# A change to a kernel

A Trainium2 kernel in raw Bass. Each change is traced through the code before it is run; then its result is given, and at the end why.

## The inputs

The reference program's inputs, by name, type and shape:

~~~text
x: float32 [100000, 64]
src: int32 [25000]
dst: int32 [25000]
edge_attr_32: float32 [25000, 32]
L0_gnn_W1: float32 [64, 128]
L0_gnn_b1: float32 [128]
L0_gnn_W2: float32 [128, 64]
L0_gnn_b2: float32 [64]
L1_gnn_W1: float32 [5, 64, 128]
L1_gnn_b1: float32 [5, 128]
L1_gnn_W2: float32 [5, 128, 64]
L1_gnn_b2: float32 [5, 64]
L1_gnn_We1: float32 [5, 32, 64]
L1_gnn_be1: float32 [5, 64]
L1_gnn_We2: float32 [5, 64, 64]
L1_gnn_be2: float32 [5, 64]
L1_gnn_res_w: float32 [5]
L1_gnn_dot_scale: float32 [5]
L1_gnn_ln_g: float32 [5, 64]
L1_gnn_ln_b: float32 [5, 64]
~~~

## The kernel

This version passes the check below. Parts that the changes do not touch are left out, as marked.

~~~python
import concourse.bass as bass
from concourse import mybir
from contextlib import ExitStack, contextmanager
fp32 = mybir.dt.float32
i32 = mybir.dt.int32
ALU = mybir.AluOpType
ACT = mybir.ActivationFunctionType
AX = mybir.AxisListType
N = 100000
E = 25000
F = 64
HID = 128
EF = 32
L = 5
# ... lines 15 to 17 left out
P = 128
ET = 8
BE = ET * P
BODIES = -(-E // BE)
EP = BODIES * BE
# ... lines 23 to 29 left out
FULL = N // (P * NB)
TAIL = (N - FULL * P * NB) // NB
CP = 125
CHAIN = CP * NB
CC = CHAIN // 2
BN = P * NB
BLK = FULL + 1
PER = -(-BLK // BODIES)
# ... lines 38 to 40 left out
STEPS = L - 1
LEN = [k + k * (k + 1) // 2 for k in range(STEPS + 1)]
BASE = [sum(LEN[1:k]) for k in range(STEPS + 2)]
SLOT = [0] + [(j - 1) * (j + 2) // 2 for j in range(1, STEPS + 2)]
# ... lines 45 to 106 stand in the diff
    eng.sem_inc(passed, 1)
def over(ap, width):
    g = ap.shape[1]
    return ap.rearrange("p (g o) -> p g o", o=1).to_broadcast([ap.shape[0], g, width])
def norm_stats(nc, dve, t, s, b, of, g0, g1, np_=P):
    for g in range(g0, g1):
        last = nc.vector.bn_stats(t["st"][0:np_, g, :], of[0:np_, g, :])
# ... lines 114 to 124 left out
def norm_rstd(nc, act, t, s, b, G, epsc, np_=P):
# ... lines 126 to 128 left out
    nc.scalar.activation(t["rs"][0:np_, 0:G], t["ln"][0:np_, 0:G], ACT.Exp, scale=-0.5).then_inc(s["rstd"], 1)
NORM_SEMS = ("stats", "moms", "dsq", "var", "logv", "rstd", "centred")
# ... lines 131 to 135 left out
def gnn_kernel(nc, x, src, dst, ea, l0w1, l0b1, l0w2, l0b2, w1, b1, w2, b2, we1, be1, we2, be2,
               res_w, dot_scale, ln_g, ln_b, out):
    def dram(name, shape, dt):
        return nc.dram_tensor(name, shape, dt, kind="Internal").ap()
    agg_d = dram("agg_d", (N + 2 * P, F), fp32)
# ... lines 141 to 146 left out
    st_d = dram("st_d", (2 * BODIES * P, 2 * ET * F), fp32)
# ... lines 148 to 221 left out
def setup_edges(nc, v):
# ... lines 223 to 228 left out
    with semaphores(nc, "") as sem, ExitStack() as ctx:
# ... lines 230 to 264 left out
        passed = sem("pool_passed")
# ... lines 266 to 417 left out
def first_sums(nc, v):
# ... lines 419 to 429 left out
    with semaphores(nc, "fs_") as sem, ExitStack() as ctx:
# ... lines 431 to 441 left out
        at = v["ZEROS"] + PER * NB * F + BLK * NB * 6
        G = flags[:, at:at + 4 * ET * F].rearrange("p (w k f) -> p w k f", w=4, k=ET)
# ... lines 444 to 450 left out
        first = sb("fs_first", [P, ET])
# ... lines 452 to 456 left out
        at = v["ZEROS"] + PER * NB * F
# ... lines 458 to 487 left out
        ROUNDS = ((0, 3), (3, 6), (6, 8))
# ... lines 489 to 492 left out
        turned = sem("turned")
# ... lines 494 to 500 left out
        xs_in = [sem(f"xs_in{q}") for q in range(PER)]
        ns_var, ns_log = sem("ns_var"), sem("ns_log")
        e_out = [sem(f"e_out{l}") for l in range(L)]
        gathered = [v["pool_sem"](f"gathered{w}") for w in range(4)]
        one_added = [v["pool_sem"](f"one_added{k}") for k in range(ET)]
# ... lines 506 to 511 left out
        passed, pe_passed = sem("pool_passed"), sem("pe_passed")
# ... lines 513 to 521 left out
        scaled, prepared, pchain = sem("scaled"), sem("prepared"), sem("pchain")
# ... lines 523 to 660 left out
        def _(sp):
            for k in body_sems:
                sp.sem_inc(s[k], CREDIT)
            for h in (0, 1):
                lo, hi = h * EP // 2, (h + 1) * EP // 2
                for k, of, o in (("src", src_d, 1), ("cur", dst_d, 1), ("prv", dst_d, 0)):
                    sp.dma_start(raw[k][:, h, :], of[lo + o:hi + o].rearrange("(q j) -> q j", j=P)).then_inc(raw_in, 16)
            lo, hi = 2, EP // 2 + 2
# ... lines 669 to 686 left out
            def load_rows(b):
                for h in (0, 1):
                    sp.wait_ge(s[f"seen{h}"], b.prev)
                    for q, tile, n in node_tiles(b, h):
                        sp.dma_start(XS[0:n, q], x[bass.ds(tile * BN, n * NB), :].rearrange("(p g) f -> p g f", g=NB)).then_inc(xs_in[q], 16)
            def store_e(b):
                for l in range(L):
                    sp.wait_ge(s[f"e2_{l}"], b.now)
                    sp.dma_start(e_d[bass.ds(b.i + l * BODIES, 1)].rearrange("o p c -> (o p) c"), E2[:, l, :]).then_inc(e_out[l], 16)
            staged(sp, BODIES, (1, load), (0, load_rows), (0, store_e))
            sp.wait_ge(flags_out, 16)
            sp.wait_ge(agg_zeroed, 16 * CLEARS)
            for l in range(L):
                sp.wait_ge(e_out[l], 16 * (BODIES + 1))
        @block.gpsimd
        def _(pool):
# ... lines 703 to 706 left out
            def next_idx(b):
                pool.wait_ge(s["act_in"], b.oldest)
                nc.gpsimd.tensor_copy(gi[:, b.w, :], natd[:, bass.ds(b.i * ET, ET)]).then_inc(s["copied"], 1)
            def ready(b):
                wait_apart(pool, passed, (s["act_in"], b.oldest), (s["copied"], b.now))
            def ready_to_add(b):
                pool.wait_ge(agg_zeroed, 16 * CLEARS)
                wait_apart(pool, passed, (s["addrs"], b.now), (s["summed"], b.now))
            def add_one(k):
                def step(b):
                    pool.indirect_dma_start(out=agg_d, out_offset=bass.IndirectOffsetOnAxis(ap=addi[:, b.u, k:k + 1], axis=0),
                                            in_=sums[:, b.u, k, :], in_offset=None, compute_op=ALU.add).then_inc(one_added[k], 16)
                return step
            def gather_one(k):
                def step(b):
                    pool.indirect_dma_start(out=G[:, b.w, k, :], out_offset=None, in_=x,
                                            in_offset=bass.IndirectOffsetOnAxis(ap=gi[:, b.w, k:k + 1], axis=0),
                                            bounds_check=N - 1, oob_is_err=False).then_inc(gathered[b.w], 16)
# ... lines 725 to 731 stand in the diff
            steps = [(4, ready), (0, ready_to_add)]
            for k in range(0, ET, 2):
                steps += [(0, add_one(k)), (0, add_one(k + 1)), (4, gather_one(k)), (4, gather_one(k + 1)), (0, landed(k)), (0, landed(k + 1))]
            staged(pool, BODIES, *steps, (0, all_added), (5, next_idx))
        @block.scalar
        def _(act):
# ... lines 738 to 746 left out
            def rstd(b):
                norm_rstd(nc, act, t, s, b, ET, epsc)
            def e_first(l):
                def step(b):
                    act.wait_ge(s[f"e_up{l}"], b.now)
                    act.wait_ge(*first_free(b, l))
                    nc.scalar.activation(E1[:, l % 4, :], UP[l][:], ACT.Relu, bias=wall[:, l, BIAS_C + 1:BIAS_C + 2], scale=KEEP).then_inc(s[f"e1_{l}"], 1)
                return step
# ... lines 755 to 761 stand in the diff
                act.wait_ge(s["selected"], b.now)
                act.wait_ge(s["added"], b.older)
                nc.scalar.copy(sums[:, b.u].rearrange("p k f -> p (k f)"), PS[4][:]).then_inc(s["summed"], 1)
            staged(act, BODIES, (0, back), (1, eat_set), (1, e_first(0)), (1, e_first(1)), (1, e_first(2)), (1, e_first(3)), (1, rstd),
# ... lines 766 to 772 left out
        def _(dve):
# ... lines 774 to 788 left out
            link(nc.vector.scalar_tensor_tensor(rowf["last"][:], rowf["eq"][:], float(FAR), rowf["dst"][:], ALU.mult, ALU.add))
            nc.vector.memset(junk[:], 0.0).then_inc(dchain, 1)
            chain[0] += 1
            dve.wait_ge(turned, 1)
# ... lines 793 to 804 left out
            nc.vector.tensor_copy(keys[:, 0, 0:P], rowf["last"][:, 0, :])
# ... lines 806 to 842 left out
            dve.sem_inc(scaled, 1)
# ... lines 844 to 846 left out
            def front(b):
                nc.vector.tensor_copy(sc[:], srcf[:, bass.ds(b.i * ET, ET)]).then_inc(s["sc_set"], 1)
                dve.wait_ge(s["sc_set"], b.now)
                dve.wait_ge(src_in[b.u], b.in2())
                dve.wait_ge(s["selected"], b.prev)
# ... lines 852 to 857 left out
                nc.vector.tensor_scalar(okm[:], sc[:], float(N), None, ALU.is_lt).then_inc(s["oks"], 1)
# ... lines 859 to 867 left out
                nc.vector.scalar_tensor_tensor(first[:], cnt[:], 0.5, okm[:], ALU.is_lt, ALU.mult).then_inc(s["firsts"], 1)
                dve.wait_ge(s["firsts"], b.now)
                nc.vector.tensor_tensor(rel[:], away[:], first[:], ALU.mult).then_inc(s["rels"], 1)
# ... lines 871 to 877 stand in the diff
                    dve.drain()
                    dve.sem_inc(s[f"seen{h}"], 1)
                return step
            def front_add(b):
# ... lines 882 to 889 left out
                dve.wait_ge(s["rstd"], b.now)
                nc.vector.scalar_tensor_tensor(H[:], t["ctr"][:], 0.0, over(t["rs"][:], F), ALU.max, ALU.mult).then_inc(s["act_in"], 1)
            def passed_tiles(b):
                nc.vector.tensor_copy(sp_now[:], signed[:, bass.ds(b.i * ET, ET)]).then_inc(s["sp_set"], 1)
                dve.wait_ge(s["search2"], b.prev)
                nc.vector.tensor_scalar(over_a[:], srcbc[0:HT, b.u, :], from_a[:, 0:1], None, ALU.is_gt)
                nc.vector.tensor_scalar(over_b[:], srcbc[0:HT + 1, b.u, :], from_b[:, 0:1], None, ALU.is_gt).then_inc(s["over"], 1)
            def find(r):
                lo, hi = ROUNDS[r]
                def step(b):
                    got = FIND[r][:, 0:(hi - lo) * KC].rearrange("p (k c) -> p k c", c=KC)
                    dve.wait_ge(s["sp_set"], b.now)
                    dve.wait_ge(s[f"search{r}"], b.now)
                    for k in range(lo, hi):
                        last = nc.vector.scalar_tensor_tensor(hit[:, k, :], got[:, k - lo, 0:P], sp_now[:, k:k + 1], places[:], ALU.is_equal, ALU.mult)
                    last.then_inc(s[f"hits{r}"], 1)
                    nc.vector.tensor_copy(BA[:, bass.ds(b.i * ET + lo, hi - lo)], got[:, :, P]).then_inc(s[f"found{r}"], 1)
                    dve.wait_ge(s[f"hits{r}"], b.now)
                    nc.vector.tensor_reduce(WS[:, bass.ds(b.i * ET + lo, hi - lo)], hit[:, lo:hi, :], AX.X, ALU.add).then_inc(s[f"counted{r}"], 1)
# ... lines 909 to 911 left out
            dve.wait_ge(s["found2"], BODIES + CREDIT)
            for r in range(3):
                dve.wait_ge(s[f"counted{r}"], BODIES + CREDIT)
# ... lines 915 to 933 left out
        def _(pe):
# ... lines 935 to 971 left out
            def back(b):
# ... lines 973 to 980 left out
            def rows(l):
                return slice(l % 2 * F, (l % 2 + 1) * F)
            def e_up(ls):
                def step(b):
                    for l in ls:
                        pe.wait_ge(*up_free(b, l))
                    wait_apart(pe, pe_passed, (s["eat_set"], b.now))
                    for l in ls:
                        nc.tensor.matmul(UP[l][:], wall[rows(l), l, E1_C:E1_C + HID], eat[rows(l), b.u, :], start=True, stop=True).then_inc(s[f"e_up{l}"], 1)
                return step
            def e_down(ls):
                def step(b):
                    for l in ls:
                        pe.wait_ge(*down_free(b, l))
                    for l in ls:
                        nc.tensor.matmul(DOWN[l][:], wall[rows(l), l, ES_C:ES_C + HID], eat[rows(l), b.u, :], start=True, stop=False)
                    for l in ls:
                        pe.wait_ge(s[f"e1_{l}"], b.now)
                        nc.tensor.matmul(DOWN[l][:], wall[:, l, E2_C:E2_C + HID], E1[:, l % 4, :], start=False, stop=True).then_inc(s[f"e_down{l}"], 1)
                return step
            def search(r):
                lo, hi = ROUNDS[r]
                def step(b):
                    pe.wait_ge(*((s["found0"], b.now) if r == 2 else (s["found1"], b.prev) if r else (s["found2"], b.prev)))
                    wait_apart(pe, pe_passed, (s["over"], b.now))
                    for k in range(lo, hi):
                        at, of = FIND[r][:, (k - lo) * KC:(k - lo + 1) * KC], (k % 2) * GRP + (k // 2) * P
                        nc.tensor.matmul(at, over_a[:, of:of + P], diff_a[:], start=True, stop=False)
                        last = nc.tensor.matmul(at, over_b[:, of:of + P], diff_b[:], start=False, stop=True)
                    last.then_inc(s[f"search{r}"], 1)
# ... lines 1011 to 1018 left out
def first_mlp(nc, v):
# ... lines 1020 to 1024 left out
    with semaphores(nc, "fm_") as sem, ExitStack() as ctx:
# ... lines 1026 to 1033 left out
        R = sb("fm_R", [P, 2, 512])
# ... lines 1035 to 1042 left out
        def rows(b):
# ... lines 1044 to 1073 left out
        def _(dve):
# ... lines 1075 to 1084 left out
            def add_sums(b):
# ... lines 1086 to 1089 left out
            def back(b):
# ... lines 1091 to 1097 left out
        def _(act):
            nc.scalar.preload_act_table_set(ACT_SET)
            def turned(b):
# ... lines 1101 to 1104 left out
            def back(b):
# ... lines 1106 to 1120 left out
        def _(pe):
            def turn(b):
# ... lines 1123 to 1129 left out
            def up(b):
# ... lines 1131 to 1137 left out
            def back(b):
# ... lines 1139 to 1152 left out
def layers(nc, v):
    x1_d, st_d, st_rows, xd_d, e_d, out = (v[k] for k in ("x1_d", "st_d", "st_rows", "xd_d", "e_d", "out"))
# ... lines 1155 to 1158 left out
    S2 = 2 * ET
    PAIRS = NB // 2
    TERMS = 1 + LEN[STEPS]
    with semaphores(nc, "ly_", clear=False) as sem, ExitStack() as ctx:
# ... lines 1163 to 1165 left out
        ST = sb("ST", [P, 4, S2, F])
# ... lines 1167 to 1198 left out
        st_in = [sem(f"st_in{w}") for w in range(4)]
        looked = [v["pool_sem"](f"looked{w}") for w in range(4)]
        ea_in = [sem(f"ea_in{w}") for w in range(4)]
        st_out = [sem("st_out0"), sem("st_out1")]
# ... lines 1203 to 1205 left out
        on_out = [sem("on_out0"), sem("on_out1")]
        edge_sems = ("idx", "src_turned", "xt", "dst_turned", "xdt", "hidden", "hb", "mlp", "msg", "scan", "sum",
                     "back_src", "back_dst", "stats", "moms", "dsq", "var", "logv", "rstd", "nb", "src_done", "done")
        s = {k: sem(k) for k in edge_sems}
        s0 = {k: sem("first_" + k) for k in ("stats", "moms", "dsq", "var", "logv", "rstd", "nb", "ready")}
        sl = {k: sem("last_" + k) for k in ("idx", "scaled", "gained", "shifted", "final", "gone")}
# ... lines 1212 to 1217 left out
        passed, pe_passed = sem("pool_passed"), sem("pe_passed")
# ... lines 1219 to 1223 left out
            return wcur[:, c:c + F].rearrange("p (o f) -> p o f", o=1).to_broadcast([P, G, F])
        def state_rows(b):
            return bass.ds(((b.layer % 2) * BODIES + b.i) * P, P)
# ... lines 1227 to 1244 stand in the diff
                sp.sem_inc(k, CREDIT)
            sp.wait_ge(cleared, 1)
            for w in range(4):
                sp.dma_start(xd_d[w * P:(w + 1) * P, :], X1[:, w, ET:, :].rearrange("p g f -> p (g f)")).then_inc(xd_out[w], 16)
                sp.wait_ge(xd_out[w], 16)
            for u in (0, 1):
                sp.dma_start(st_d[u * P:(u + 1) * P, :], NS[:, u].rearrange("p g f -> p (g f)")).then_inc(st_out[u], 16)
                sp.wait_ge(st_out[u], 16)
                sp.dma_start(out[u * CHAIN:(u + 1) * CHAIN, :].rearrange("(p g) f -> p g f", g=NB), ON[0:CP, u]).then_inc(on_out[u], 16)
                sp.wait_ge(on_out[u], 16)
            def load_ea(b):
                sp.wait_ge(s["msg"], b.oldest)
                sp.dma_start(E2[:, b.w, :], e_d[bass.ds(b.layer * BODIES + b.i, 1)].rearrange("o p c -> (o p) c")).then_inc(ea_in[b.w], 16)
# ... lines 1258 to 1274 stand in the diff
                sp.dma_start(XN[:, b.w], x1_d[node_rows(b), :].rearrange("(p g) f -> p g f", g=NB)).then_inc(xn_in[b.w], 16)
            def load_targets(b):
                sp.wait_ge(sl["gone"], b.at(2, L - 1))
                sp.dma_start(XD[:, b.u].rearrange("p g f -> p (g f)"), xd_d[bass.ds(b.i * P, P), :]).then_inc(xd_in[b.u], 16)
            def store_first(b):
                sp.wait_ge(s["done"], b.now)
                sp.wait_ge(s["src_done"], b.now)
                sp.dma_start(st_d.rearrange("(r a) f -> a r f", r=2)[bass.ds(b.i * P, P)],
                             NS[:, b.u].rearrange("p (o g) f -> p o (g f)", o=1).to_broadcast([P, 2, S2 * F])).then_inc(st_out[b.u], 16)
            def store_state(b):
                sp.wait_ge(s["done"], b.now)
                sp.wait_ge(s["src_done"], b.now)
                sp.dma_start(st_d[state_rows(b), :], NS[:, b.u].rearrange("p g f -> p (g f)")).then_inc(st_out[b.u], 16)
            def store_nodes(b):
                sp.wait_ge(sn["row"], b.now)
                sp.dma_start(out[node_rows(b), :].rearrange("(p g) f -> p g f", g=NB), ON[0:CP, b.u]).then_inc(on_out[b.u], 16)
            def begin(l):
                if isinstance(l, int):
# ... lines 1293 to 1301 stand in the diff
                pool.wait_ge(s0["ready"], b.oldest)
                nc.gpsimd.tensor_copy(gi[:, b.w, 0:ET], srci[:, bass.ds(b.i * ET, ET)])
                nc.gpsimd.tensor_copy(gi[:, b.w, ET:], dsti[:, bass.ds(b.i * ET, ET)]).then_inc(s["idx"], 1)
            def gather_x1(b):
                wait_apart(pool, passed, (s["idx"], b.now), (xd_out[b.w], b.in4()), (rows_clear, b.w + 1))
                for k in range(S2):
                    pool.indirect_dma_start(out=X1[:, b.w, k, :], out_offset=None, in_=x1_d,
                                            in_offset=bass.IndirectOffsetOnAxis(ap=gi[:, b.w, k:k + 1], axis=0),
                                            bounds_check=N - 1, oob_is_err=False).then_inc(x1_in[b.w], 16)
            def idx(b):
                pool.wait_ge(s["src_turned"], b.oldest)
                nc.gpsimd.tensor_copy(gi[:, b.w, 0:ET], pidx[:, bass.ds((b.layer + 1) % 2, 1), bass.ds(b.i * ET, ET)].rearrange("p o k -> p (o k)")).then_inc(s["idx"], 1)
            def look(b):
                wait_apart(pool, passed, (s["idx"], b.now), (st_in[b.w], b.in4(skip=1)))
                for k in range(ET):
                    pool.indirect_dma_start(out=ST[:, b.w, k, :], out_offset=None, in_=st_rows,
                                            in_offset=bass.IndirectOffsetOnAxis(ap=gi[:, b.w, k:k + 1], axis=0),
                                            bounds_check=2 * ROWS - 1, oob_is_err=False).then_inc(looked[b.w], 16)
            def last_idx(b):
# ... lines 1321 to 1327 stand in the diff
                                            bounds_check=N - 1, oob_is_err=False).then_inc(scattered[b.u], 16)
            def scattered_all(b):
                pool.wait_ge(scattered[b.u], b.in2(ET, skip=L - 1))
                pool.sem_inc(sl["gone"], 1)
            def begin(l):
# ... lines 1333 to 1344 stand in the diff
                def step(b):
                    pe.wait_ge(*ready(b))
                    pe.wait_ge(s["xdt"], b.prev)
                    for k in range(ET // 2):
                        last = nc.tensor.transpose(IN[:, k * P:(k + 1) * P],
                                                   ST[:, b.w, 2 * k:2 * k + 2, :].rearrange("p a f -> p (a f)"), ident[:])
                    last.then_inc(s["src_turned"], 1)
                return step
            turn_first = turn_src(lambda b: (s0["ready"], b.now))
            turn_next = turn_src(lambda b: (looked[b.w], b.in4(ET, skip=1)))
            def turn_dst(b):
                pe.wait_ge(s["xt"], b.now)
                for k in range(ET // 2):
                    last = nc.tensor.transpose(IN[:, k * P:(k + 1) * P],
                                               ST[:, b.w, ET + 2 * k:ET + 2 * k + 2, :].rearrange("p a f -> p (a f)"), ident[:])
                last.then_inc(s["dst_turned"], 1)
            def up(b):
                pe.wait_ge(s["xt"], b.now)
                pe.wait_ge(s["hb"], b.prev)
# ... lines 1364 to 1367 left out
            def down(b):
                pe.wait_ge(s["hb"], b.now)
                pe.wait_ge(s["msg"], b.prev)
# ... lines 1371 to 1374 left out
            def back_src(b):
                pe.wait_ge(s["xt"], b.now)
                pe.wait_ge(s["src_done"], b.prev)
                for k in range(ET // 2):
                    last = nc.tensor.transpose(BACK_SRC[:, k * P:(k + 1) * P], XT[:, b.u, k * P:(k + 1) * P], ident[:])
                last.then_inc(s["back_src"], 1)
            def join(b):
# ... lines 1382 to 1385 left out
                def step(b):
                    pe.wait_ge(s["sum"], b.now)
                    pe.wait_ge(*done(b))
                    for k in range(ET // 2):
                        last = nc.tensor.transpose(BACK_DST[:, k * P:(k + 1) * P], XDT[:, b.u, k * P:(k + 1) * P], ident[:])
                    last.then_inc(s["back_dst"], 1)
                return step
            def n_in(b):
                pe.wait_ge(sn["centred"], b.now)
                pe.wait_ge(sn["cf"], b.prev)
# ... lines 1396 to 1399 left out
            def n_pair(q):
                def step(b):
                    pe.wait_ge(sn["t"], b.now)
                    if q:
                        pe.wait_ge(sn[f"sq{q - 1}"], b.now)
                    else:
                        pe.wait_ge(sn["out"], b.of(-2))
                    for a in (0, 1):
                        last = nc.tensor.matmul(NODE[a][0:CP, 0:LEAD], TT[a * F:(a + 1) * F, b.w, q * CP:(q + 1) * CP],
                                                rhs[a * F:(a + 1) * F, :], start=True, stop=True)
                    last.then_inc(sn[f"pair{q}"], 1)
                return step
            def n_cross(b):
# ... lines 1413 to 1417 left out
            def n_coef(b):
                wait_apart(pe, pe_passed, (sn[f"s{L - 1}"], b.now), (sn[f"sq{PAIRS - 1}"], b.of(1)))
                nc.tensor.transpose(NODE0[0:NB * SROW, 0:CP], SS[:, b.w].rearrange("p g c -> p (g c)"), ident[0:CP, 0:CP]).then_inc(sn["coef"], 1)
            def n_final(b):
# ... lines 1422 to 1426 left out
                last.then_inc(sn["fin"], 1)
            def begin(l):
                pe.wait_ge(weights, l + 1)
# ... lines 1430 to 1438 stand in the diff
            nc.scalar.preload_act_table_set(ACT_SET)
            def bias(c):
                return wcur[:, BIAS_C + c:BIAS_C + c + 1]
            def xt(b):
                act.wait_ge(s["src_turned"], b.now)
                act.wait_ge(s["mlp"], b.older)
                act.wait_ge(s["back_src"], b.older)
                nc.scalar.activation(XT[:, b.u, :], IN[:], ACT.Identity, bias=bias(5), scale=bias(4)).then_inc(s["xt"], 1)
            def xt_last(b):
                act.wait_ge(s["src_turned"], b.now)
                act.wait_ge(s["mlp"], b.older)
                nc.scalar.activation(XT[:, b.u, :], IN[:], ACT.Identity, bias=bias(5), scale=bias(4)).then_inc(s["xt"], 1)
            def xdt(b):
                act.wait_ge(s["dst_turned"], b.now)
                act.wait_ge(s["back_dst"], b.older)
                nc.scalar.activation(XDT[:, b.u, :], IN[:], ACT.Identity, bias=bias(5), scale=bias(4)).then_inc(s["xdt"], 1)
            def hb(b):
                act.wait_ge(s["hidden"], b.now)
                act.wait_ge(s["mlp"], b.prev)
                nc.scalar.activation(HB[:].rearrange("p a c -> p (a c)"), PS2[:], ACT.Relu, bias=bias(0), scale=KEEP).then_inc(s["hb"], 1)
            def rstd0(b):
                act.wait_ge(s0["nb"], b.prev)
                norm_rstd(nc, act, t0, s0, b, S2, epsc)
            def keep_targets(b):
                act.wait_ge(x1_in[b.w], b.in4(S2))
                act.dma_start(xd_d[bass.ds(b.i * P, P), :], X1[:, b.w, ET:, :].rearrange("p g f -> p (g f)")).then_inc(xd_out[b.w], 16)
            def enter(lo, hi):
                def step(b):
                    if lo == 0:
                        act.wait_ge(s0["nb"], b.now)
                        act.wait_ge(s["dst_turned"], b.oldest)
                    for g in range(lo, hi):
                        last = nc.scalar.activation(ST[:, b.w, g, :], X1[:, b.w, g, :], ACT.Relu, bias=t0["nb"][:, g:g + 1], scale=t0["rs"][:, g:g + 1])
                    if hi == S2:
                        last.then_inc(s0["ready"], 1)
                return step
            def rstd(G):
                def step(b):
                    act.wait_ge(s["nb"], b.prev)
                    norm_rstd(nc, act, t1, s, b, G, epsc)
                return step
            def apply_dst(b):
# ... lines 1481 to 1484 left out
            def apply_src(b):
# ... lines 1486 to 1491 left out
            def apply_last(b):
                act.wait_ge(s["nb"], b.now)
                act.wait_ge(sl["gained"], b.at(2, L - 1))
# ... lines 1495 to 1497 left out
                last.then_inc(sl["scaled"], 1)
            def n_t(b):
# ... lines 1500 to 1502 left out
            def n_sq(q):
                def step(b):
                    act.wait_ge(sn[f"pair{q}"], b.now)
                    act.wait_ge(sn[f"red{(q - 2) % PAIRS}"], b.now if q > 1 else b.prev)
                    nc.scalar.activation(SQ[:, q % 2], NODES[0:CP, :].rearrange("p (a c) -> p a c", a=2)[:, :, 0:LEAD],
                                         ACT.Square).then_inc(sn[f"sq{q}"], 1)
                return step
            def n_s(q):
                def step(b):
                    act.wait_ge(sn[f"v{q}"], b.now)
                    if q:
                        nc.scalar.activation(LV[:], RV[:], ACT.Ln).then_inc(sn[f"ln{q}"], 1)
                    else:
                        nc.scalar.activation(LV[:], RV[:], ACT.Ln, bias=eps2c[0:CP, 0:1]).then_inc(sn[f"ln{q}"], 1)
                    act.wait_ge(sn[f"ln{q}"], b.now)
                    if q == 0:
                        act.wait_ge(sn["coef"], b.oldest)
                    nc.scalar.activation(SS[:, b.w, :, q + 1], LV[:], ACT.Exp, scale=0.5).then_inc(sn[f"s{q}"], 1)
                    if q == L - 1:
                        act.wait_ge(sn["out"], b.older)
                        nc.scalar.activation(AL[:, b.u, :], LV[:], ACT.Exp, scale=-0.5).then_inc(sn["alpha"], 1)
                return step
            def n_coef_set(b):
                act.wait_ge(sn["coef"], b.now)
                act.wait_ge(sn["fin"], b.prev)
                nc.scalar.copy(SST[:], NODE0[0:NB * SROW, 0:CP]).then_inc(sn["coef_set"], 1)
            def begin(l):
# ... lines 1530 to 1540 stand in the diff
            for w in range(4):
                nc.vector.memset(X1[:, w], 0.0).then_inc(rows_clear, 1)
            nc.vector.memset(NS[:], 0.0)
            nc.vector.memset(ON[:], 0.0)
# ... lines 1545 to 1558 left out
            def shifts(t, s, b, G):
                dve.wait_ge(s["rstd"], b.now)
                nc.vector.scalar_tensor_tensor(t["nb"][:, 0:G], t["tw"][:, 0:G], -0.5, t["rs"][:, 0:G], ALU.mult, ALU.mult).then_inc(s["nb"], 1)
            def enter_stats(b):
                dve.wait_ge(x1_in[b.w], b.in4(S2))
                for g in range(S2):
                    last = nc.vector.bn_stats(t0["st"][:, g, :], X1[:, b.w, g, :])
                last.then_inc(s0["stats"], 1)
                moments(t0, s0, b, S2, P, t0["var"][:, 0:S2])
            def enter_shifts(b):
                dve.wait_ge(s0["ready"], b.prev)
                shifts(t0, s0, b, S2)
            def msg(b):
                dve.wait_ge(s["mlp"], b.now)
                dve.wait_ge(ea_in[b.w], b.in4())
                nc.vector.scalar_tensor_tensor(MSG[:], MLP[:], wcur[:, BIAS_C + 2:BIAS_C + 3], E2[:, b.w, :], ALU.add, ALU.mult).then_inc(s["msg"], 1)
            def scan(b):
                dve.wait_ge(s["msg"], b.now)
# ... lines 1577 to 1580 left out
            def join(b):
# ... lines 1582 to 1587 left out
            def add_sums(b):
# ... lines 1589 to 1591 left out
            def stats_src(b):
# ... lines 1593 to 1595 left out
            def stats_dst(b):
# ... lines 1597 to 1600 left out
            def norm(G):
                def step(b):
                    moments(t1, s, b, G, P, t1["var"][:, 0:G])
                return step
            def norm_shifts(done, G):
                def step(b):
                    dve.wait_ge(*done(b))
                    shifts(t1, s, b, G)
                return step
            def gain_last(b):
# ... lines 1611 to 1614 left out
            def sum_last(b):
                dve.wait_ge(sl["shifted"], b.at(0, L - 1))
                dve.wait_ge(sl["gained"], b.at(0, L - 1))
                nc.vector.tensor_tensor(XD[:, b.u], XD[:, b.u], zi[:, b.u], ALU.add).then_inc(sl["final"], 1)
            def n_stats(b):
# ... lines 1620 to 1623 left out
            def n_moments(b):
                moments(tn, sn, b, NB, CP, NV[:, b.w, :])
            def n_centre(b):
                dve.wait_ge(sn["in"], b.prev)
                nc.vector.scalar_tensor_tensor(CT[:], over(tn["tw"][:], F), -0.5, XN[:, b.w], ALU.mult, ALU.add).then_inc(sn["centred"], 1)
            def n_cf(b):
# ... lines 1630 to 1632 left out
            def n_red(q):
                def step(b):
                    dve.wait_ge(sn[f"sq{q}"], b.now)
                    nc.vector.tensor_reduce(WT[:, b.u, 2 * q:2 * q + 2, :, 0], SQ[:, q % 2].rearrange("p a (l f) -> p a l f", f=F),
                                            AX.X, ALU.add).then_inc(sn[f"red{q}"], 1)
                return step
            def n_v(q):
                def step(b):
                    if q == 0:
                        for k in range(PAIRS):
                            dve.wait_ge(sn[f"red{k}"], b.now)
                        dve.wait_ge(sn[f"ln{L - 1}"], b.prev)
                        nc.vector.scalar_tensor_tensor(RV[:], NV[:, b.w, :], EPS, WT[:, b.u, :, 0, 0], ALU.mult, ALU.add).then_inc(sn["v0"], 1)
                        return
                    n, at = LEN[q], SLOT[q]
                    dve.wait_ge(sn["cf"], b.now)
                    dve.wait_ge(sn[f"s{q - 1}"], b.now)
                    nc.vector.tensor_tensor(SV[:, :, at:at + q + 1], SS[:, b.w, :, 0:q + 1], SS[:, b.w, :, q:q + 1].to_broadcast([CP, NB, q + 1]),
                                            ALU.mult).then_inc(sn[f"m{q}"], 1)
                    dve.wait_ge(sn[f"m{q}"], b.now)
                    nc.vector.tensor_tensor(WT[:, b.u, :, q, 1:1 + n], SV[:, :, 0:n], CF[:, b.u, :, BASE[q]:BASE[q] + n], ALU.mult).then_inc(sn[f"w{q}"], 1)
                    dve.wait_ge(sn[f"w{q}"], b.now)
                    nc.vector.tensor_reduce(RV[:], WT[:, b.u, :, q, 0:1 + n], AX.X, ALU.add).then_inc(sn[f"v{q}"], 1)
                return step
            def n_out(b):
                dve.wait_ge(sn["fin"], b.now)
                dve.wait_ge(sn["alpha"], b.now)
                dve.wait_ge(on_out[b.u], b.in2())
                nc.vector.tensor_tensor(ON[0:CP, b.u], NODE0[0:CP, :].rearrange("p (g f) -> p g f", g=NB), over(AL[:, b.u, :], F),
                                        ALU.mult).then_inc(sn["out"], 1)
            def n_add(b):
                dve.wait_ge(sn["out"], b.now)
                nc.vector.tensor_tensor(ON[0:CP, b.u], ON[0:CP, b.u], XN[:, b.w], ALU.add).then_inc(sn["row"], 1)
            def begin(l):
                dve.wait_ge(s["done"], b_done(l))
                dve.wait_ge(s["src_done"], b_done(l))
                if isinstance(l, int):
                    nc.vector.tensor_copy(wcur[:], wall[:, l, :]).then_inc(weights, 1)
                else:
                    nc.vector.tensor_copy(wcur[:], wall[:, bass.ds(l, 1), :].rearrange("p o c -> p (o c)")).then_inc(weights, 1)
# ... lines 1673 to 1689 stand in the diff
_OUTS = [((100000, 64), 'float32')]
def kernel(**inputs):
    import numpy as _np
# ... lines 1693 to 1697 left out
    for name in _INS:
        a = _np.ascontiguousarray(inputs[name])
        arrays[f"in_{name}_dram"] = a
        args.append(nc.dram_tensor(f"in_{name}_dram", a.shape, _mybir.dt.from_np(a.dtype), kind="ExternalInput").ap())
    for i, (shape, dtype) in enumerate(_OUTS):
        dt = _mybir.dt.from_np(_np.dtype(dtype))
        args.append(nc.dram_tensor(f"out_{i}_dram", shape, dt, kind="ExternalOutput").ap())
# ... lines 1705 to 1708 left out
~~~

## The check

Each version is built for the chip and then run in the instruction-level simulator with its race detector on. The run must end, and the outputs must be finite and agree with the reference within bounds. A version can fail by a data race, a semaphore race, a deadlock, NaN or inf, wrong values, a read of memory that it has not written, or a refusal by the build. The simulator fills memory that was never written with NaN and refuses most reads of bytes that still belong to an earlier tile.

## Change 1, to the kernel above

~~~diff
--- before.py
+++ after.py
@@ -45,62 +45,71 @@
 COEF = BASE[STEPS + 1]
 LOADS = 4 + 2 * 11 + 4
 LEAD = L * F
+HELD = 3
+LEAD_TILES = 4
+NODE_TILES = (N // CHAIN - LEAD_TILES) // STEPS
 SROW = L + 1
 CREDIT = 8
 class Body:
-    def __init__(self, eng, c, j, count, layer, turn):
-        self.eng, self.i, self.u, self.w, self.x, self.known = eng, j * turn + c, c % 2, c % 4, c % 8, {}
-        self.c, self.j, self.count, self.layer, self.turn = c, j, count, layer, turn
+    def __init__(self, eng, c, j, count, layer, turn, known, lead=0, ends=False):
+        self.eng, self.i, self.u, self.w, self.x, self.known = eng, j * turn + c, c % 2, c % 4, c % 8, known
+        self.c, self.j, self.count, self.layer, self.turn, self.lead, self.ends = c, j, count, layer, turn, lead, ends
     def value(self, key, x):
         if key not in self.known:
             self.known[key] = x if isinstance(x, int) else self.eng.snap(x)
         return self.known[key]
+    def own(self, key, x):
+        return self.value((*key, self.count, self.c), x)
     def at(self, back, skip=0):
-        return self.value(("at", back, skip), (self.layer - skip) * self.count + self.i + 1 + CREDIT - back)
+        return self.value(("at", self.count, self.c - back, skip), (self.layer - skip) * self.count + self.lead + self.i + 1 + CREDIT - back)
     now = property(lambda self: self.at(0))
     prev = property(lambda self: self.at(1))
     older = property(lambda self: self.at(2))
     oldest = property(lambda self: self.at(4))
     eighth = property(lambda self: self.at(8))
     def of(self, d):
-        if isinstance(self.i, int):
-            d = min(d, self.count - 1 - self.i)
+        if self.ends:
+            d = min(d, -1 - self.i)
         return self.at(-d)
     def in2(self, m=1, more=0, skip=0):
-        uses = (self.layer - skip) * ((self.count + 1 - self.u) // 2) + self.j * (self.turn // 2) + self.c // 2 + 1
-        return self.value(("in2", m, more, skip), uses * (16 * m) + 16 * more)
+        uses = (self.layer - skip) * ((self.count + 1 - self.u) // 2) + self.lead // 2 + self.j * (self.turn // 2) + self.c // 2 + 1
+        return self.own(("in2", m, more, skip), uses * (16 * m) + 16 * more)
     def in4(self, m=1, more=0, skip=0):
-        uses = (self.layer - skip) * ((self.count + 3 - self.w) // 4) + self.j * (self.turn // 4) + self.c // 4 + 1
-        return self.value(("in4", m, more, skip), uses * (16 * m) + 16 * more)
+        uses = (self.layer - skip) * ((self.count + 3 - self.w) // 4) + self.lead // 4 + self.j * (self.turn // 4) + self.c // 4 + 1
+        return self.own(("in4", m, more, skip), uses * (16 * m) + 16 * more)
     def in8(self, m=1):
-        return self.value(("in8", m), (self.j * (self.turn // 8) + self.c // 8 + 1) * (16 * m))
-END = 3
-def free(ahead, step):
+        return self.own(("in8", m), (self.j * (self.turn // 8) + self.c // 8 + 1) * (16 * m))
+def node(ahead, step):
     return ahead, step, True
-def staged(eng, count, *stages, layer=0, turn=4):
+def staged(eng, count, *stages, layer=0, turn=4, begin=None, nodes=None):
     top = max(stage[0] for stage in stages)
-    apart = any(len(stage) > 2 for stage in stages)
-    def beside(c, j, lo, hi, kinds=(False, True)):
-        bodies = {}
+    first, last, ends = nodes or (0, 0, False)
+    ticks = first - max((stage[0] for stage in stages if len(stage) > 2), default=0)
+    def beside(c, j, hi):
+        bodies, known = {}, {}
         for ahead, step, *kind in stages:
-            if lo <= c + ahead < hi and bool(kind) in kinds:
-                if ahead not in bodies:
-                    bodies[ahead] = Body(eng, c + ahead, j, count, layer, turn)
-                step(bodies[ahead])
+            at = c + ahead
+            if not kind and 0 <= at < hi:
+                key = at, False
+                if key not in bodies:
+                    bodies[key] = Body(eng, at, j, count, layer, turn, known)
+            elif kind and (last > 0 if not isinstance(j, int) else first <= at < last if c < 0 else c == 0 and j * turn + at < last):
+                key = at, True
+                if key not in bodies:
+                    bodies[key] = Body(eng, at, j, NODE_TILES, layer, turn, known, lead=LEAD_TILES, ends=ends)
+            else:
+                continue
+            step(bodies[key])
     turns = (count - top) // turn
-    for kinds in ((True,), (False,)) if apart else ((False, True),):
-        for c in range(-top, 0):
-            beside(c, 0, 0, count, kinds)
+    for c in range(min(-top, ticks), 0):
+        if c == -2 and begin:
+            begin(layer)
+        beside(c, 0, count)
     with eng.Fori(0, turns) as j:
         for c in range(turn):
-            beside(c, j, 0, count)
-    rest = count - turn * turns
-    end = END if apart else 0
-    for c in range(rest - end):
-        beside(c, turns, 0, rest)
-    for kinds in ((False,), (True,)):
-        for c in range(rest - end, rest):
-            beside(c, turns, 0, rest, kinds)
+            beside(c, j, count)
+    for c in range(count - turn * turns):
+        beside(c, turns, count - turn * turns)
 def wait_apart(eng, passed, *waits):
     for semaphore, value in waits:
         eng.wait_ge(semaphore, value)
@@ -725,7 +734,7 @@
                 return step
             def landed(k):
                 def step(b):
-                    wait_apart(pool, passed, (one_added[k], b.value("adds", (b.i + 1) * 16)))
+                    wait_apart(pool, passed, (one_added[k], b.own(("adds",), (b.i + 1) * 16)))
                 return step
             def all_added(b):
                 pool.sem_inc(s["added"], 1)
@@ -755,7 +764,7 @@
             def e_second(l):
                 def step(b):
                     act.wait_ge(s[f"e_down{l}"], b.now)
-                    act.wait_ge(e_out[l], b.value(("e_out", l), (b.i + 1) * 16))
+                    act.wait_ge(e_out[l], b.own(("e_out", l), (b.i + 1) * 16))
                     nc.scalar.activation(E2[:, l, :], DOWN[l][:], ACT.Identity, bias=wall[:, l, BIAS_C + 3:BIAS_C + 4]).then_inc(s[f"e2_{l}"], 1)
                 return step
             def back(b):
@@ -871,7 +880,7 @@
             def node_stats(h):
                 def step(b):
                     for q, tile, n in node_tiles(b, h):
-                        dve.wait_ge(xs_in[q], b.value("xs_in", (b.i + 1) * 16))
+                        dve.wait_ge(xs_in[q], b.own(("xs_in",), (b.i + 1) * 16))
                         at = tile * NB
                         for g in range(NB):
                             nc.vector.bn_stats(xst[0:n, bass.ds(at + g, 1), :].rearrange("p o c -> p (o c)"), XS[0:n, q, g, :])
@@ -1227,18 +1236,20 @@
         def before_rows(b):
             return bass.ds((((b.layer + 1) % 2) * BODIES + b.i) * P, P)
         def node_rows(b):
-            return bass.ds((b.layer * BODIES + b.i) * CHAIN, CHAIN)
+            return bass.ds((b.layer * NODE_TILES + LEAD_TILES + b.i) * CHAIN, CHAIN)
         def final_body(b):
             return isinstance(b.i, int) and b.i == BODIES - 1
         def once(b):
-            return b.value("once", b.layer + 1)
-        def all_layers(eng, begin, first, middle, last):
-            staged(eng, BODIES, *first, layer=0)
+            return b.own(("once",), b.layer + 1)
+        def all_layers(eng, begin, first, middle, last, inside=True):
+            def run(l, stages, nodes):
+                if not inside:
+                    begin(l)
+                staged(eng, BODIES, *stages, layer=l, begin=begin if inside else None, nodes=nodes)
+            staged(eng, BODIES, *first, nodes=(-LEAD_TILES, NODE_TILES, False))
             with eng.Fori(1, L - 1) as l:
-                begin(l)
-                staged(eng, BODIES, *middle, layer=l)
-            begin(L - 1)
-            staged(eng, BODIES, *last, layer=L - 1)
+                run(l, middle, (-HELD, NODE_TILES, False))
+            run(L - 1, last, (-HELD, 0, True))
         @block.sync
         def _(sp):
             for k in (*s.values(), *s0.values(), *sl.values(), *sn.values()):
@@ -1258,17 +1269,20 @@
             def load_ahead(b):
                 if not final_body(b):
                     return
-                sp.wait_ge(s["dst_turned"], b.now)
+                stored = [b.own(("first four", u), b.layer * (16 * ((BODIES + 1 - u) // 2)) + 16 * 3) for u in (0, 1)]
+                rows = [bass.ds(((b.layer % 2) * BODIES + w) * P, P) for w in range(4)]
+                turned = b.now
+                sp.wait_ge(s["dst_turned"], turned)
                 for u in (0, 1):
-                    sp.wait_ge(st_out[u], b.value(("first four", u), b.layer * (16 * ((BODIES + 1 - u) // 2)) + 16 * 3))
+                    sp.wait_ge(st_out[u], stored[u])
                 for w in range(4):
-                    sp.dma_start(ST[:, w].rearrange("p g f -> p (g f)"), st_d[bass.ds(((b.layer % 2) * BODIES + w) * P, P), :]).then_inc(st_in[w], 16)
+                    sp.dma_start(ST[:, w].rearrange("p g f -> p (g f)"), st_d[rows[w], :]).then_inc(st_in[w], 16)
             def load_state(b):
                 if isinstance(b.i, int) and b.i < 4:
                     return
                 sp.wait_ge(s["dst_turned"], b.oldest)
                 for u in (0, 1):
-                    sp.wait_ge(st_out[u], b.value(("stored", u), b.layer * (16 * ((BODIES + 1 - u) // 2)) + 16))
+                    sp.wait_ge(st_out[u], b.own(("stored", u), b.layer * (16 * ((BODIES + 1 - u) // 2)) + 16))
                 sp.dma_start(ST[:, b.w].rearrange("p g f -> p (g f)"), st_d[before_rows(b), :]).then_inc(st_in[b.w], 16)
             def load_nodes(b):
                 sp.wait_ge(sn["row"], b.oldest)
@@ -1293,9 +1307,9 @@
                     for w in range(4):
                         sp.wait_ge(xd_out[w], 16 * ((BODIES + 3 - w) // 4) + 16)
             all_layers(sp, begin,
-                       [(4, load_ea), free(4, load_nodes), (0, load_ahead), (0, store_first), free(0, store_nodes)],
-                       [(4, load_ea), free(4, load_nodes), (4, load_state), (0, load_ahead), (0, store_state), free(0, store_nodes)],
-                       [(4, load_ea), (4, load_state), (1, load_targets)])
+                       [(4, load_ea), node(4, load_nodes), (0, load_ahead), (0, store_first), node(0, store_nodes)],
+                       [(4, load_ea), node(4, load_nodes), (4, load_state), (0, load_ahead), (0, store_state), node(0, store_nodes)],
+                       [(4, load_ea), (4, load_state), (1, load_targets), node(0, store_nodes)], inside=False)
         @block.gpsimd
         def _(pool):
             def first_idx(b):
@@ -1321,7 +1335,8 @@
                 pool.wait_ge(sl["gone"], b.at(4, L - 1))
                 nc.gpsimd.tensor_copy(li[:, b.w, :], lasti[:, bass.ds(b.i * ET, ET)]).then_inc(sl["idx"], 1)
             def scatter(b):
-                wait_apart(pool, passed, (sl["idx"], b.at(0, L - 1)), (sl["final"], b.at(0, L - 1)))
+                wait_apart(pool, passed, (sl["idx"], b.at(0, L - 1)), (sl["final"], b.at(0, L - 1)),
+                           *((on_out[u], 16 * (N // CHAIN // 2) + 16) for u in (0, 1)))
                 for k in range(ET):
                     pool.indirect_dma_start(out=out, out_offset=bass.IndirectOffsetOnAxis(ap=li[:, b.w, k:k + 1], axis=0),
                                             in_=XD[:, b.u, k, :], in_offset=None,
@@ -1333,12 +1348,9 @@
                 pool.wait_ge(weights, 1)
                 for u in (0, 1):
                     pool.wait_ge(st_out[u], l * (16 * ((BODIES + 1 - u) // 2)) + 16)
-                if isinstance(l, int):
-                    for u in (0, 1):
-                        pool.wait_ge(on_out[u], 16 * (L - 1) * ((BODIES + 1 - u) // 2) + 16)
             all_layers(pool, begin, [(4, first_idx), (3, gather_x1)],
                        [(4, idx), (3, look)],
-                       [(4, idx), (1, last_idx), (0, scatter), (3, look), (0, scattered_all)])
+                       [(4, idx), (1, last_idx), (3, look), (0, scatter), (0, scattered_all)], inside=False)
         @block.tensor
         def _(pe):
             def turn_src(ready):
@@ -1430,9 +1442,10 @@
             first_dst, last_dst = back_dst(lambda b: (s["done"], b.prev)), back_dst(lambda b: (sl["scaled"], b.at(1, L - 1)))
             def order(turn, nodes):
                 if not nodes:
-                    return [(1, down), (2, turn), (1, join), (1, last_dst), (2, turn_dst), (2, up)]
-                return [(1, down), free(0, n_coef), free(1, n_cross), free(0, n_final), (1, back_src), free(2, n_in), (2, turn), (1, join),
-                        (1, first_dst), free(2, n_pair(0)), (2, turn_dst), free(2, n_pair(1)), (2, up), free(2, n_pair(2)), free(2, n_pair(3))]
+                    return [(1, down), node(0, n_coef), node(1, n_cross), node(0, n_final), node(2, n_in), (2, turn), (1, join), (1, last_dst),
+                            node(2, n_pair(0)), (2, turn_dst), node(2, n_pair(1)), (2, up), node(2, n_pair(2)), node(2, n_pair(3))]
+                return [(1, down), node(0, n_coef), node(1, n_cross), node(0, n_final), (1, back_src), node(2, n_in), (2, turn), (1, join),
+                        (1, first_dst), node(2, n_pair(0)), (2, turn_dst), node(2, n_pair(1)), (2, up), node(2, n_pair(2)), node(2, n_pair(3))]
             all_layers(pe, begin, order(turn_first, True), order(turn_next, True), order(turn_next, False))
         @block.scalar
         def _(act):
@@ -1530,11 +1543,13 @@
                 act.wait_ge(weights, l + 1)
             def order(nodes):
                 if not nodes:
-                    return [(0, apply_last), (2, xt_last), (2, xdt), (1, rstd(ET)), (2, hb)]
-                return [free(1, n_s(0)), free(0, n_coef_set), (0, apply_src), (0, apply_dst), free(2, n_t), free(1, n_s(1)), (2, xt), free(2, n_sq(0)), free(1, n_s(2)),
-                        (1, rstd(S2)), (2, xdt), free(2, n_sq(1)), free(1, n_s(3)), (2, hb), free(2, n_sq(2)), free(1, n_s(4)), free(2, n_sq(3))]
-            entering = [free(1, n_s(0)), free(0, n_coef_set), (0, apply_src), (0, apply_dst), free(2, n_t), (3, rstd0), free(1, n_s(1)), (2, xt), (3, keep_targets), (3, enter(0, 8)), free(2, n_sq(0)), free(1, n_s(2)),
-                        (1, rstd(S2)), (2, xdt), free(2, n_sq(1)), free(1, n_s(3)), (2, hb), (3, enter(8, 12)), free(2, n_sq(2)), free(1, n_s(4)), (3, enter(12, S2)), free(2, n_sq(3))]
+                    return [node(1, n_s(0)), node(0, n_coef_set), (0, apply_last), node(2, n_t), node(1, n_s(1)), (2, xt_last), node(2, n_sq(0)),
+                            node(1, n_s(2)), (2, xdt), node(2, n_sq(1)), (1, rstd(ET)), node(1, n_s(3)), (2, hb), node(2, n_sq(2)), node(1, n_s(4)),
+                            node(2, n_sq(3))]
+                return [node(1, n_s(0)), node(0, n_coef_set), (0, apply_src), (0, apply_dst), node(2, n_t), node(1, n_s(1)), (2, xt), node(2, n_sq(0)), node(1, n_s(2)),
+                        (1, rstd(S2)), (2, xdt), node(2, n_sq(1)), node(1, n_s(3)), (2, hb), node(2, n_sq(2)), node(1, n_s(4)), node(2, n_sq(3))]
+            entering = [node(1, n_s(0)), node(0, n_coef_set), (0, apply_src), (0, apply_dst), node(2, n_t), (3, rstd0), node(1, n_s(1)), (2, xt), (3, keep_targets), (3, enter(0, 8)), node(2, n_sq(0)), node(1, n_s(2)),
+                        (1, rstd(S2)), (2, xdt), node(2, n_sq(1)), node(1, n_s(3)), (2, hb), (3, enter(8, 12)), node(2, n_sq(2)), node(1, n_s(4)), (3, enter(12, S2)), node(2, n_sq(3))]
             all_layers(act, begin, entering, order(True), order(False))
         @block.vector
         def _(dve):
@@ -1673,17 +1688,19 @@
             def b_done(l):
                 return l * BODIES + CREDIT
             def order(enter_, entered_):
-                return ([free(1, n_v(0)), (1, msg), free(1, n_cf)] + enter_ + [(1, scan), free(1, n_v(1)), (1, join), (1, add_sums)] + entered_ +
-                        [free(0, n_out), (1, stats_src), free(0, n_add), (1, stats_dst), free(1, n_v(2)), (1, norm(S2)), free(2, n_red(0)),
-                         (1, norm_shifts(lambda b: (s["src_done"], b.prev), S2)), free(1, n_v(3)), free(3, n_stats), free(2, n_red(1)), free(3, n_moments),
-                         free(1, n_v(4)), free(2, n_red(2)), free(3, n_centre), free(2, n_red(3))])
-            entering = [free(1, n_v(0)), (1, msg), free(1, n_cf), (1, scan), (3, enter_stats), free(1, n_v(1)), (1, join), (1, add_sums), (3, enter_shifts),
-                        free(0, n_out), (1, stats_src), free(0, n_add), (1, stats_dst), free(1, n_v(2)), (1, norm(S2)), free(2, n_red(0)),
-                         (1, norm_shifts(lambda b: (s["src_done"], b.prev), S2)), free(1, n_v(3)), free(3, n_stats), free(2, n_red(1)), free(3, n_moments),
-                         free(1, n_v(4)), free(2, n_red(2)), free(3, n_centre), free(2, n_red(3))]
+                return ([node(1, n_v(0)), (1, msg), node(1, n_cf)] + enter_ + [(1, scan), node(1, n_v(1)), (1, join), (1, add_sums)] + entered_ +
+                        [node(0, n_out), (1, stats_src), node(0, n_add), (1, stats_dst), node(1, n_v(2)), (1, norm(S2)), node(2, n_red(0)),
+                         (1, norm_shifts(lambda b: (s["src_done"], b.prev), S2)), node(1, n_v(3)), node(3, n_stats), node(2, n_red(1)), node(3, n_moments),
+                         node(1, n_v(4)), node(2, n_red(2)), node(3, n_centre), node(2, n_red(3))])
+            entering = [node(1, n_v(0)), (1, msg), node(1, n_cf), (1, scan), (3, enter_stats), node(1, n_v(1)), (1, join), (1, add_sums), (3, enter_shifts),
+                        node(0, n_out), (1, stats_src), node(0, n_add), (1, stats_dst), node(1, n_v(2)), (1, norm(S2)), node(2, n_red(0)),
+                         (1, norm_shifts(lambda b: (s["src_done"], b.prev), S2)), node(1, n_v(3)), node(3, n_stats), node(2, n_red(1)), node(3, n_moments),
+                         node(1, n_v(4)), node(2, n_red(2)), node(3, n_centre), node(2, n_red(3))]
             all_layers(dve, begin, entering, order([], []),
-                       [(1, msg), (0, gain_last), (1, scan), (0, sum_last), (1, join), (1, add_sums), (1, stats_dst), (1, norm(ET)),
-                        (1, norm_shifts(lambda b: (sl["scaled"], b.at(1, L - 1)), ET)), (2, lambda b: None)])
+                       [node(1, n_v(0)), (1, msg), node(1, n_cf), (0, gain_last), (1, scan), (0, sum_last), node(1, n_v(1)), (1, join), (1, add_sums),
+                        node(0, n_out), (1, stats_dst), node(0, n_add), node(1, n_v(2)), (1, norm(ET)), node(2, n_red(0)),
+                        (1, norm_shifts(lambda b: (sl["scaled"], b.at(1, L - 1)), ET)), node(1, n_v(3)), node(2, n_red(1)), node(1, n_v(4)),
+                        node(2, n_red(2)), node(2, n_red(3))])
 _INS = ['x', 'src', 'dst', 'edge_attr_32', 'L0_gnn_W1', 'L0_gnn_b1', 'L0_gnn_W2', 'L0_gnn_b2', 'L1_gnn_W1',
         'L1_gnn_b1', 'L1_gnn_W2', 'L1_gnn_b2', 'L1_gnn_We1', 'L1_gnn_be1', 'L1_gnn_We2', 'L1_gnn_be2',
         'L1_gnn_res_w', 'L1_gnn_dot_scale', 'L1_gnn_ln_g', 'L1_gnn_ln_b']
~~~

### Trace

1. Hunks in order.
- Constants: `HELD`, `LEAD_TILES`, `NODE_TILES`.
- `Body`: shared `known`, `own`, `lead`, `ends`. `free` becomes `node`.
- `staged`: takes `begin` and `nodes`; node stages get their own tile range and are no longer drained per layer.
- `b.value` becomes `b.own` at `one_added`, `e_out`, `xs_in`.
- `node_rows`, `once`, `all_layers`: tile index and layer carry-over.
- `load_ahead`: values are computed before the waits.
- SP stage lists: node stages renamed; the last layer gains `node(0, store_nodes)`.
- Pool: `scatter` gains `on_out` waits, `begin` loses its `on_out` waits, and `look` moves before `scatter`.
- PE, ACT and DVE `order`: the last layer gains node stages. These use XN, CT, TT, SQ, SS, ON, the NODE PSUM banks and the `sn` semaphores.

2. Sizes. E=25000 and BE=1024 give BODIES=25. NB is left out, but `PAIRS = NB // 2`, q running to 3, and the old four layers of 25 tiles fit NB=8. Then CHAIN=1000 and there are 100 tiles. LEAD_TILES=4 gives NODE_TILES=(100-4)//4=24. Layer 0 is meant to own i=-4..23 (28 tiles) and layers 1 to 3 own 24 each, so 28+72=100. `node_rows` gives tile l*24+4+i, covering 0..99. The partition is right.

3. Do the counters agree for layer 0? At i=-4, `at(0)` = 0+4-4+1+8 = 9, which is CREDIT plus the first tile. `in4` is 0 + 4//4 + 0 + (-4)//4 + 1 = 1 use. `in2` is 2-2+1 = 1. For layer 1, i=0: `at(0)` = 24+4+0+1+8 = 37, the 29th tile, which is right provided each tile raises each semaphore exactly once.

4. Can the shared `known` mix up edge and node values? The `at` key carries `count`, 25 against 24, and `self.c - back`; within one tick j and layer are fixed. `own` adds count and c. No collision appears.

5. Which node tiles does each stage run in one layer? Tops are SP 4, DVE 3 or 2, ACT 3 or 2, PE 2; `(count - top) // turn` is 5 for all of them. The loop therefore covers ticks 0..19 with `last > 0`. The remainder allows only `c == 0 and j * turn + at < last`, which is tick 20 with 20+ahead < 24. A stage of ahead a thus ends at tile min(20+a, 23):
- a=0 ends at 20.
- a=1 ends at 21.
- a=2 ends at 22.
- a=3 and a=4 end at 23.

6. Where does the next layer resume? Tile i=-3 of layer l is tile 21 of layer l-1. The prologue test is `first <= at < last if c < 0`, with first=-3 and `ticks = first - max(...)`. On SP ticks is -3-4=-7, so `load_nodes` (a=4) runs at=-3 at c=-7. On DVE ticks is -6, so `n_stats` (a=3) runs at=-3 at c=-6. The bound is on `at`, not on the tick, so every stage starts at -3.

7. Is that a continuation or a repeat? For a=0 it continues: 20, then 21. For a=1, tile 21 was already done. For a=2, tiles 21 and 22 were done. For a=3 and a=4, tiles 21, 22 and 23 were done. So in layer 1 `load_nodes` reloads three tiles, `n_stats`/`n_moments`/`n_centre` repeat three, and `n_in`, `n_t`, `n_sq` repeat two. No guard in the steps skips a repeat; `load_nodes` shows only a wait and the DMA.

8. What does the reload touch? Layer 1, i=-3 is tile 25 with w=(-3)%4=1. `sp.wait_ge(sn["row"], b.oldest)` asks for 24+4-3+1+8-4=30, that is, rows of tiles 0..21. SP passed more than that at tick 20, where `store_nodes` waited for tile 24. Then `XN[:, b.w]` slot 1 is written again although tile 25 is still needed: its `n_add` has a=0 and runs in layer 1 at c=-3, reading `XN[:, b.w]`.

9. Does a wait order that DMA against the DVE reads? `n_centre(-3)` and `n_add(-3)` read XN slot 1. The wait lines of `n_stats` are left out, but any `xn_in[b.w]` wait through `in4` counts one use per tile: 6+1+(-3)//4+1 = 7 uses. Uses in slot 1 are tiles 1, 5, ..., 25, which is 7, so layer 0's load already met it. The reload is the eighth increment and `in4` for tile 25 does not ask for it. DVE's `begin` comes only at c=-2, after these reads start, and waits on `done` and `src_done`, not on the reload. The write and the reads are unordered. The Trainium skill's DMA page says that only the full completion count shows data has landed, and here that count is met by the earlier DMA.

10. A second place, independent of DMA: CT. `n_centre(b)` writes `CT[:]` after `sn["in"] >= b.prev`. Its layer-1 repeat for tile 25 needs only `in` of tile 24, long reached. PE's `n_in` for the same tiles waits `sn["centred"] >= b.now`, already met since layer 0 centred up to tile 27. `n_in`'s body is left out, but the CT handshake between `centred` and `in` is its evident use. DVE's rewrite and the PE read then have no ordering either. The surplus also persists: `centred` stays three ahead per boundary and `pair0`, `sq0` two ahead, so later tiles pass waits early.

11. Could it hang first? Repeats only add increments, and all these waits are greater-or-equal with unique-tile targets, so they become looser. No cycle appears in the printed lines.

12. Other places. `load_ahead` only moves value computation. `scatter`'s new wait asks `on_out[u]` for 16*50+16=816: 50 stores per parity plus the initial one; `store_nodes` (a=0) runs 25+24+24+24+3=100 times, so the count is reached. In `of` with `ends`, i=-1 gives d=min(1,0)=0, so the final `n_coef` does not wait past the last tile. The last layer omits the a=3 and a=4 stages, consistent with those tiles being done already, yet repeats a=1 and a=2 work.

13. Weighing. Layer 0 looks sound. At the first layer boundary the repeated node stages rewrite XN and CT under waits that earlier increments have already met. Unordered accesses to the same SBUF bytes come first; ambiguous semaphore waits and wrong values would follow. The forecast is a data race.

Verdict before the run: it fails with a data race (chance of passing: 5 in 100).

### Result

The version failed with a data race.

~~~text
RaceCondition: Single-core race (core 0)
READ(ly_tn_st) without proper synchronization with prior op WRITE(ly_tn_st) which is DVE instruction #5013, but this READ is only synchronized with DVE instructions through #5011.
Prior Instruction I-14298 : DVE BNStats wait:S[ly_xn_in1]>=R[DVE_tmp_14295] out=[dt.float32@ly_tn_st_set:[[48, 125], [1, 6]]] in=[dt.float32@ly_XN_set+512:[[2048, 125], [1, 64]]] 
Current Instruction I-14311 : DVE TensorTensor wait:S[ly_n_stats]>=R[DVE_tmp_14308] out=[dt.float32@ly_tn_tw_set:[[8, 125], [1, 8]]] in=[dt.float32@ly_tn_st_set+1:[[48, 125], [6, 8]], dt.float32@ly_tn_st_set+4:[[48, 125], [6, 8]]] op=AluOpType.add 
~~~

## Trying a fix

Steps 6 and 7 found it. `n_stats` repeats, so `ly_n_stats` is already high: I-14311 passes before BNStats #5013 (I-14298, waiting on `ly_xn_in1`) is covered, only #5011 being ordered. A repair must start each later-layer stage one tile past its previous end.

~~~diff
--- before.py
+++ after.py
@@ -84,5 +84,5 @@
 def staged(eng, count, *stages, layer=0, turn=4, begin=None, nodes=None):
     top = max(stage[0] for stage in stages)
-    first, last, ends = nodes or (0, 0, False)
+    first, last, ends, held = nodes or (0, 0, False, 0)
     ticks = first - max((stage[0] for stage in stages if len(stage) > 2), default=0)
     def beside(c, j, hi):
@@ -94,5 +94,5 @@
                 if key not in bodies:
                     bodies[key] = Body(eng, at, j, count, layer, turn, known)
-            elif kind and (last > 0 if not isinstance(j, int) else first <= at < last if c < 0 else c == 0 and j * turn + at < last):
+            elif kind and (last > 0 if not isinstance(j, int) else first + min(ahead, held) <= at < last if c < 0 else c == 0 and j * turn + at < last):
                 key = at, True
                 if key not in bodies:
@@ -1247,8 +1247,8 @@
                     begin(l)
                 staged(eng, BODIES, *stages, layer=l, begin=begin if inside else None, nodes=nodes)
-            staged(eng, BODIES, *first, nodes=(-LEAD_TILES, NODE_TILES, False))
+            staged(eng, BODIES, *first, nodes=(-LEAD_TILES, NODE_TILES, False, 0))
             with eng.Fori(1, L - 1) as l:
-                run(l, middle, (-HELD, NODE_TILES, False))
-            run(L - 1, last, (-HELD, 0, True))
+                run(l, middle, (-HELD, NODE_TILES, False, HELD))
+            run(L - 1, last, (-HELD, 0, True, HELD))
         @block.sync
         def _(sp):
~~~

Layers end at min(20+a, 23); later ones now start at min(a-3, 0), which is the next tile, also for a=4. Layer 0 still starts at -4. Every stage that raises a semaphore then runs once per tile, 100 times in all, so the targets match. The risk lies in left-out node steps and buffers that may be shared with last-layer edge work, which the first fault could have hidden. Passing is likelier than not. Chance of passing: 77 in 100.

The patched version passed the check.

The run confirms that resuming each stage at its next tile removes the race, and that the left-out steps and shared buffers feared in the forecast raised no second fault in the simulator; the patched version was not run on a chip. The patch cures the fault: it adds no wait and keeps the carry-over across layers. The five edits depend on one another and were tested together. The printed code shows no other place to mend.

## Why change 1 failed

The rule is in the code: `at` turns a tile number into a wait target, so each tile must raise each semaphore once. Before the change `staged` ran every stage over tiles 0 to 24 of each layer and drained it there, which kept counts and tiles in step.

A chip would be at risk: the Trainium skill's VectorE page says DRAIN does not make a same-engine read-after-write safe.

The trace in hindsight. Step 7 decided it, and steps 5 to 7 hold. Step 13 has the mechanism but not the reported pair: it names "rewrite XN and CT", while the reported bytes are `ly_tn_st`, written by `n_stats`. Step 10's principle, `centred` already met, is the same mechanism on `stats`.

Steps 9 and 10 rested on left-out bodies (`n_stats`, `n_in`); the message confirms a wait on `ly_xn_in1`. The XN and CT pairs were not reported, and the patched version has no repeated load or centre. Step 2's inferred NB=8 agrees with the printed access patterns.

To carry over. When software-pipelined stages with different lookaheads are carried across an outer loop, check for each lookahead that the next layer resumes one tile after the last one done, since a repeat leaves greater-or-equal waits already met.
